# A change to a kernel

A Trainium2 kernel in raw Bass. Each change is traced through the code before it is run; then its result is given, and at the end why.

## The inputs

From the reference program:

~~~python
kernel_name = 'mk_conv_attn_hybrid_d2_conv_nchw128_r2_6cfd5d'
~~~

The reference program's inputs, by name, type and shape:

~~~text
x: float32 [2, 64, 32, 32]
L0_conv_Wq: float32 [64, 64]
L0_conv_bq: float32 [64]
L0_conv_Wk: float32 [64, 64]
L0_conv_bk: float32 [64]
L0_conv_Wv: float32 [64, 64]
L0_conv_bv: float32 [64]
L0_conv_Wo: float32 [64, 64]
L0_conv_bo: float32 [64]
L0_conv_gn_w: float32 [64]
L0_conv_gn_b: float32 [64]
L1_attn_v_matrix: float32 [4, 8, 1, 64, 64]
L1_attn_q_matrix: float32 [4, 8, 1, 64, 64]
L1_ffn_router_w: float32 [64, 8]
L1_ffn_router_b: float32 [8]
L1_ffn_expert_w: float32 [8, 64, 64]
L1_ffn_expert_b: float32 [8, 64]
~~~

## The kernel

This version passes the check below. Parts that the changes do not touch are left out, as marked.

~~~python
from contextlib import ExitStack
from concourse import mybir
ALU = mybir.AluOpType
ACT = mybir.ActivationFunctionType
AX_X = mybir.AxisListType.X
AX_XY = mybir.AxisListType.XY
AX_XYZ = mybir.AxisListType.XYZ
F32 = mybir.dt.float32
F32R = mybir.dt.float32r
BF16 = mybir.dt.bfloat16
U32 = mybir.dt.uint32
P = 128
B = 2
C = 64
N = 1024
H = 8
DH = C // H
NH = 512
HALVES = N // NH
TT = N // P
QB = 256
QT = QB // P
PP = H // 2
BLOCKS = [(b, pp, qh) for b in range(B) for pp in range(PP) for qh in range(HALVES)]
UNITS = TT * len(BLOCKS)
HT = NH // P
VW = 32
LAYERS = 4
NHEAD = 8
E = 8
SCALE = float(DH) ** -0.5
EPS = 1e-5
PARTS = 3
HG = 4
MAX_ROW = 96
SPLIT = 2
OPERAND_LOADS = 10
COMBOS = SPLIT * SPLIT
HEAD_AT = 64
TOP_ROW = COMBOS * DH
HALF_ROWS = 64
SCORE_ROWS = TOP_ROW + SPLIT
CHUNKS = (("q", 0), ("k", 0), ("k", 1), ("q", 1))
BY_POOL_CHUNK = 3
WARM_COLS = 256
SMALL_BANK = 3
TOGETHER = 2
RUNS = UNITS // TOGETHER
RUNS_OF = TT // TOGETHER
LEAD = TT + 2
CATCH_UP = (0, 1)
FILL_FROM = 7
FILL = 8
DIRECT = 2
NORM_LAG = 3
NORM_AFTER = 5
LAST = len(BLOCKS) - 1
ATTN_T_BANKS = (2, 0, 2)
ST_BANKS = (4, 5, 6)
WIDE_BANKS = (0, 2, 4)
WIDE_SMALL = 6
PV_BANK = 7
P_RING = 8
IN_REST = 11
PROJ_BANKS = (1, 3)
CEN_BANKS = (0, 2, 4, 5)
QUARTER = N // P // 4
LN1_ORDER = (2, 3, 0, 1)
PIECES = ((0, 4), (4, 6), (6, 8))
YT_BANKS = (6, 7, 0, 1)
GT_BANKS = (2, 5)
GB_BANKS = (3, 4, 0, 1, 5)
MOE_BANKS = (6, 7)
OUT_PIECES = ((0, NH), (NH, NH + QB), (NH + QB, N))
GB_LAG = 4
MOE = [(c, b, k) for c in range(2) for k in range(E // 2) for b in range(B)]
BY_POOL = [i for i in range(len(MOE)) if i % 3 == 1]
BY_DVE = [i for i in range(len(MOE)) if i not in BY_POOL]
SCALED = 6
def conv_attn_hybrid_kernel(nc, x, wqk, sel, wv, wo, cols, bv_row, vt, q_pairs, router, expw, expb, rb_row, consts, cbf, ones, out):
    with ExitStack() as ctx:
        def sb(name, shape, dt=F32):
            return ctx.enter_context(nc.sbuf_tensor(name, shape, dt))
        def sem(name):
            return ctx.enter_context(nc.semaphore(name))
        parts_dram = nc.dram_tensor("parts_scratch", (B, SPLIT, P, N), F32, kind="Internal").ap()
        psum = ctx.enter_context(nc.psum_tensor("psum", [P, 8, 512], F32))
# ... lines 88 to 126 left out
        probs = sb("probs", [P, P_RING, 2, NH])
        o_sb = sb("o_sb", [P, 2, QB])
# ... lines 129 to 174 left out
        names = (
            "warm w_rep_zero in_x0 in_x1 in_w in_cols in_eye in_wqk1 in_v in_c in_bv idle_ready eye_rep_ready tops_zero marks_ready w_rep_ready  fill_ready padded in_fill "
            "small_full rep_cols_ready rep_full rep_act rep_dve rep_pool first_row_in ident_r_ready v_out parts0 parts0_in parts1 in_rest zeroed_v v_ready qk_full v_full "
            "slot_full slot_free st_full st_done rden_ready normed last_full last_normed attn_t_full attn_t_copied pv_done o_copied out_written pool_chain max_split "
            "dve_chain proj_full crw_full crw_ready mean_ready mean_full dev_ready var_full "
            "aff_ready affine_done t1_ready cen1_full sq1_ready z_ready gram0_full zt_full zt_ready gv_full gv_act gv_dve "
            "m_full w_ready u_full u_ready tt_full tt_ready gram_full gram_ready attn2_full t2_ready cen2_full sq2_ready "
            "y_ready yt_full yt_ready logits_read delta_ready exp2_ready gate_zeroed gate_split gt_full "
            "gt0_ready var_ready root_ready rstd_ready gt1_ready gb_full gb_copied scaled_dve scaled_pool moe_done out_done expb_split").split()
        S = {n: sem(n) for n in names}
        ops_in = [sem(f"ops_in{slot}") for slot in range(B * PP)]
        mrow_in = [sem(f"mrow_in{i}") for i in range(2)]
        parts_out = [sem(f"parts_out{b}") for b in range(B)]
        def max_jobs(g):
            start = LEAD + TOGETHER * (g + sum(e < g for e in CATCH_UP))
            return [v for v in range(start, start + TOGETHER * (1 + (g in CATCH_UP))) if v < UNITS]
        def max_of(v):
            blk, k = divmod(v, TT)
            return blk, k // 2, 1 - k % 2
        def scores_of(g):
            a, b = TOGETHER * g, TOGETHER * g + 1
            return [(a, 0), (b, 0), (a, 1), (b, 1)] if max_jobs(g) else [(a, 0), (a, 1), (b, 0), (b, 1)]
        def block_of_rows(g):
            blk = (g + 3) // RUNS_OF
            return blk if (g + 3) % RUNS_OF == 0 and DIRECT <= blk <= LAST else None
        def block_of_output(g):
            blk = (g - 1) // RUNS_OF - 1
            return blk if (g - 1) % RUNS_OF == 0 and 0 <= blk < LAST else None
        ST_JOBS = [("max_r", 0, 0)]
        for g in range(RUNS):
            if max_jobs(g):
                ST_JOBS += [("scores", u, h) for u, h in scores_of(g)]
            else:
                ST_JOBS += [("unit", u, 0) for u in range(TOGETHER * g, TOGETHER * (g + 1))]
            if g == 0:
                ST_JOBS += [("qk", hf, 0) for hf in range(HALVES)]
            if g == RUNS_OF - 2:
                ST_JOBS.append(("max_r", 1, 0))
            if block_of_output(g) is not None:
                ST_JOBS.append(("out_t", block_of_output(g), 0))
            if block_of_rows(g) is not None:
                ST_JOBS.append(("max_t", block_of_rows(g), 0))
        st_index = {job: q for q, job in enumerate(ST_JOBS)}
        first_wide = min(n for kind, n, _ in ST_JOBS if kind == "unit")
        wide_at = st_index["unit", first_wide, 0]
        def st_banks(q):
            kind, n, _ = ST_JOBS[q]
            if kind == "unit":
                bank = WIDE_BANKS[(n - first_wide) % len(WIDE_BANKS)]
                return (bank, bank + 1)
            return (WIDE_SMALL if q > wide_at else ST_BANKS[q % len(ST_BANKS)],)
        def st_before(q):
            return max((p for p in range(q) if set(st_banks(p)) & set(st_banks(q))), default=-1)
        def exp_of(u, h):
            return st_index["unit", u, 0] if u >= first_wide else st_index["scores", u, h]
        block = ctx.enter_context(nc.Block())
        @block.sync
        def _(sp):
            sp.dma_start(x_sb[:, 0:NH], x[:, 0:NH]).then_inc(S["in_x0"], 16)
            sp.dma_start(wqk_sb[:, 0, :], wqk[:, 0, :]).then_inc(S["in_w"], 16)
            sp.dma_start(consts_sb[:, 0, :], consts[:, 0:P]).then_inc(S["in_eye"], 16)
            sp.dma_start(cols_sb[:], cols).then_inc(S["in_cols"], 16)
            sp.dma_start(x_sb[:, NH:], x[:, NH:]).then_inc(S["in_x1"], 16)
            sp.dma_start(wv_sb[:], wv).then_inc(S["in_v"], 16)
            sp.dma_start(bv_sb[:], bv_row).then_inc(S["in_bv"], 16)
            sp.dma_start(wqk_sb[:, 1, :], wqk[:, 1, :]).then_inc(S["in_wqk1"], 16)
            def ones_rows(b):
                sp.wait_ge(S["fill_ready"], 1)
                sp.wait_ge(S["padded"], 2 * (b + 1))
                slots = slice(1, PP) if b == 0 else slice(PP, B * PP)
                for i in range(2):
                    at = HEAD_AT * i + TOP_ROW
                    sp.dma_start(kop[at:at + SPLIT, slots, :].rearrange("p a (c n) -> p (a c) n", n=NH).bitcast(F32),
                                 fill[:, 0:1, :].broadcast_to([SPLIT, HALVES * (slots.stop - slots.start), NH])
                                 ).then_inc(S["in_fill"], 16)
            def store_parts(b):
                sp.wait_ge(S[f"parts{b}"], HALVES)
                for s in range(SPLIT):
                    sp.dma_start(parts_dram[b, s, :, :], part[s][:, b, :]).then_inc(parts_out[b], 16)
            def operands(slot):
                b, pp = divmod(slot, PP)
                sp.wait_ge(parts_out[b], 16 * SPLIT)
                rows = parts_dram[b].rearrange("s (d v) n -> (s d) v n", d=DH)
                for i in range(2):
                    q, k = 2 * pp + i, H + 2 * pp + i
                    for op, v, at, first, size in ((qop, q, 0, 0, 2 * DH), (kop, k, 0, 0, 2 * DH),
                                                   (qop, q, 2 * DH, 0, 2 * DH), (kop, k, 2 * DH, DH, DH),
                                                   (kop, k, 3 * DH, 0, DH)):
                        to = HEAD_AT * i + at
                        sp.dma_start(op[to:to + size, slot, :].bitcast(F32),
                                     rows[first:first + size, v, :]).then_inc(ops_in[slot], 16)
            def max_rows(i):
                b, pp, qh = BLOCKS[i]
                sp.wait_ge(S["st_done"], st_index["max_t", i, 0] + 1)
                for h in range(2):
                    at = HEAD_AT * h + TOP_ROW
                    sp.dma_start(qop[at:at + SPLIT, b * PP + pp, qh * NH:(qh + 1) * NH].bitcast(F32),
                                 max_row[h * SPLIT * HT:(h + 1) * SPLIT * HT, i % 2, :]).then_inc(mrow_in[i % 2], 16)
# ... lines 273 to 302 left out
            for n, (first, end) in enumerate(OUT_PIECES):
                sp.wait_ge(S["out_done"], n + 1)
                sp.dma_start(out[:, first:end], res[:, first:end]).then_inc(S["out_written"], 16)
            sp.wait_ge(S["out_written"], 16 * len(OUT_PIECES))
        @block.tensor
        def _(pe):
# ... lines 309 to 312 left out
            def rep_constants():
                pe.wait_ge(S["eye_rep_ready"], 4)
                pe.wait_ge(S["in_cols"], 16)
                for w in range(2):
                    last = nc.tensor.matmul(psum[:, SMALL_BANK, w:w + 1], eye_rep[:, w, :], cols_sb[:, 0:1],
                                            start=True, stop=True, skip_group_check=True)
                last.then_inc(S["small_full"], 1)
# ... lines 320 to 326 left out
            def queries_and_keys(b, hf, bank):
                return nc.tensor.matmul(psum[:, bank, :], wqk_sb[:, b, :], x_sb[:, hf * NH:(hf + 1) * NH],
                                        start=True, stop=True)
            def v_tiles(first):
                c = first // 4
                for t in range(first, first + 2):
                    last = nc.tensor.matmul(psum[:, 6 + c, (t % 4) * P:(t % 4 + 1) * P], x_sb[:, t * P:(t + 1) * P],
                                            wv_sb[:], start=True, stop=True, skip_group_check=True)
                if first % 4 == 2:
                    last.then_inc(S["v_full"], 1)
            def max_half(v, c):
                blk, t, h = max_of(v)
                b, pp, qh = BLOCKS[blk]
                at = slice(HEAD_AT * h, HEAD_AT * h + HALF_ROWS)
                if c == 0:
                    if v >= 2:
                        pe.wait_ge(S["slot_free"], v - 1)
                    if v == 0:
                        pe.wait_ge(S["rep_cols_ready"], 2)
                        pe.wait_ge(S["rep_dve"], 2)
                    if v == TT:
                        pe.wait_ge(S["rep_pool"], 1)
                    if v % (HALVES * TT) == 0 and blk:
                        pe.wait_ge(S["in_fill"], 32 * (b + 1))
                        pe.wait_ge(ops_in[b * PP + pp], 16 * OPERAND_LOADS)
                elif v == 0:
                    pe.wait_ge(S["rep_dve"], 3)
                last = nc.tensor.matmul(psum[:, 2 * (v % 2) + c, :],
                                        qop[at, b * PP + pp, qh * NH + t * P:qh * NH + (t + 1) * P],
                                        kop[at, b * PP + pp, c * NH:(c + 1) * NH], start=True, stop=True)
                if c == HALVES - 1:
                    last.then_inc(S["slot_full"], 1)
            def st_free(job):
                q = st_index[job]
                if st_before(q) >= 0:
                    pe.wait_ge(S["st_done"], st_before(q) + 1)
                return st_banks(q)[0]
            def scores(u, h):
                blk, mt = divmod(u, TT)
                b, pp, qh = BLOCKS[blk]
                if mt == 0:
                    if blk < DIRECT and h == 0:
                        pe.wait_ge(S["first_row_in"], blk + 1)
                    elif blk < DIRECT:
                        pe.wait_ge(S["st_done"], st_index["max_r", blk, 0] + 1)
                    else:
                        pe.wait_ge(mrow_in[blk % 2], 32 * ((blk - DIRECT) // 2 + 1))
                if u == 0 and h == 0:
                    pe.wait_ge(S["v_out"], 1)
                if u < first_wide:
                    bank = st_free(("scores", u, h))
                elif h == 0:
                    bank = st_free(("unit", u, 0))
                    if bank < 4:
                        pe.wait_ge(S["slot_free"], UNITS - (1 - bank // 2))
                else:
                    bank = st_banks(st_index["unit", u, 0])[1]
                at = slice(HEAD_AT * h, HEAD_AT * h + HALF_ROWS)
                last = nc.tensor.matmul(psum[:, bank, :], kop[at, b * PP + pp, mt * P:(mt + 1) * P],
                                        qop[at, b * PP + pp, qh * NH:(qh + 1) * NH],
                                        start=True, stop=True)
                if u < first_wide or h == 1:
                    last.then_inc(S["st_full"], 1)
            def rows_of_max(blk):
                pe.wait_ge(S["max_split"], blk + 1)
                bank = st_free(("max_r", blk, 0))
                for t in range(HT):
                    last = nc.tensor.matmul(psum[:, bank, t * P:(t + 1) * P], max_wide[:, t, :], ident_r[:],
                                            start=True, stop=True, skip_group_check=True)
                last.then_inc(S["st_full"], 1)
            def fill():
                for _ in range(FILL):
                    nc.tensor.matmul(psum[:, ST_BANKS[1], 0:P], idle[:, 0:P], idle[:],
                                     start=True, stop=True, skip_group_check=True)
            def maxima_to_rows(blk):
                pe.wait_ge(S["max_split"], blk + 1)
                bank = st_free(("max_t", blk, 0))
                nc.tensor.transpose(psum[0:SPLIT * 2 * HT, bank, 0:P], max_part[:, blk % 2, :, :, :].rearrange("p h s t -> p (h s t)"),
                                    ident).then_inc(S["st_full"], 1)
            def output_to_tokens(blk, bank):
                pe.wait_ge(S["o_copied"], blk + 1)
                for q in range(QT):
                    last = nc.tensor.transpose(psum[:, bank, q * P:(q + 1) * P],
                                               o_sb[:, blk % 2, q * P:(q + 1) * P], ident)
                return last
            def attn_to_channels(i):
                if i == 0:
                    pe.wait_ge(S["slot_free"], UNITS)
                    pe.wait_ge(S["normed"], LAST)
                else:
                    pe.wait_ge(S["last_normed"], 1)
                    pe.wait_ge(S["attn_t_copied"], i - 1)
                for q, tile in enumerate(range(*PIECES[i])):
                    last = nc.tensor.transpose(psum[:, ATTN_T_BANKS[i], q * P:(q + 1) * P], attn[:, tile, :, :], ident)
                last.then_inc(S["attn_t_full"], 1)
            def values(u):
                blk, mt = divmod(u, TT)
                b, pp, qh = BLOCKS[blk]
                pe.wait_ge(S["st_done"], max(exp_of(u, h) for h in range(2)) + 1)
                if mt == 0 and blk:
                    pe.wait_ge(S["o_copied"], blk)
                if u == 0:
                    pe.wait_ge(S["v_ready"], 1)
                for y in range(2):
                    for h in range(2):
                        j = 2 * y + h
                        last = nc.tensor.matmul(psum[j * VW:(j + 1) * VW, PV_BANK, 0:QB].rearrange("p (x n) -> p x n", x=2),
                                                v_aug[:, mt, b, 2 * pp + h, :],
                                                probs[:, u % P_RING, h, :].rearrange("p (x y n) -> p x y n", x=2, y=2)[:, :, y, :],
                                                start=mt == 0, stop=mt == TT - 1, skip_group_check=True)
                last.then_inc(S["pv_done"], 1)
            def keep_warm(n, bank):
                for _ in range(n):
                    nc.tensor.matmul(psum[:, bank, 0:WARM_COLS], ident_bf, cbf_sb[:, 1:1 + WARM_COLS // P, :],
                                     start=True, stop=True, skip_group_check=True)
            def project(i):
                first, end = PIECES[i]
                pe.wait_ge(S["attn_t_copied"], i + 1)
                if i == 0:
                    pe.wait_ge(S["in_rest"], 16 * IN_REST)
                    pe.wait_ge(S["in_c"], 16)
                nc.tensor.matmul(psum[:, PROJ_BANKS[first // 4], first % 4 * P:(first % 4 + end - first) * P], wo_sb[:],
                                 attn_t[:, first * P:end * P], start=True, stop=True,
                                 skip_group_check=True).then_inc(S["proj_full"], 1)
            for v in range(LEAD):
                if v in (2, 3):
                    hf = v - 2
                    pe.wait_ge(S["rep_dve"], hf + 1)
                    queries_and_keys(0, hf, 4 + hf).then_inc(S["qk_full"], 1)
                elif 4 <= v < 8:
                    if v == 4:
                        pe.wait_ge(S["in_v"], 16)
                        pe.wait_ge(S["rep_dve"], 3)
                    elif v == 6:
                        pe.wait_ge(S["rep_act"], len(CHUNKS) + 1)
                    v_tiles(2 * (v - 4))
                for c in range(HALVES):
                    max_half(v, c)
                if v == FILL_FROM:
                    pe.wait_ge(S["parts0_in"], 2 * HALVES)
                if FILL_FROM <= v < LEAD - 1:
                    fill()
            rows_of_max(0)
            for g in range(RUNS):
                s = scores_of(g)
                jobs = max_jobs(g)
                if jobs:
                    if g == 0:
                        max_half(jobs[0], 0)
                        max_half(jobs[0], 1)
                    scores(*s[0])
                    if g:
                        max_half(jobs[0], 0)
                    scores(*s[1])
                    if g:
                        max_half(jobs[0], 1)
                    if g:
                        values(TOGETHER * (g - 1))
                    max_half(jobs[1], 0)
                    scores(*s[2])
                    max_half(jobs[1], 1)
                    scores(*s[3])
                    if g == 0:
                        for hf, v in enumerate(jobs[2:]):
                            pe.wait_ge(S["in_wqk1"], 16)
                            queries_and_keys(1, hf, st_free(("qk", hf, 0))).then_inc(S["st_full"], 1)
                            for c in range(HALVES):
                                max_half(v, c)
                    else:
                        for c in range(HALVES):
                            for v in jobs[2:]:
                                max_half(v, c)
                else:
                    for u, h in s:
                        scores(u, h)
                if g == RUNS_OF - 2:
                    rows_of_max(1)
                if block_of_output(g) is not None:
                    blk = block_of_output(g)
                    output_to_tokens(blk, st_free(("out_t", blk, 0))).then_inc(S["st_full"], 1)
                if block_of_rows(g) is not None:
                    maxima_to_rows(block_of_rows(g))
                if g:
                    for u in range(TOGETHER * (g - 1) + bool(jobs), TOGETHER * g):
                        values(u)
            for u in range(UNITS - TOGETHER, UNITS):
                values(u)
            attn_to_channels(0)
            project(0)
            output_to_tokens(LAST, ATTN_T_BANKS[1]).then_inc(S["last_full"], 1)
            attn_to_channels(1)
            attn_to_channels(2)
            project(1)
            keep_warm(6, PV_BANK)
            project(2)
            nc.tensor.matmul(psum[:, 6, 0:B * E], centre, rw_sb[:], start=True, stop=True).then_inc(S["crw_full"], 1)
            keep_warm(10, PV_BANK)
            pe.wait_ge(S["mean_ready"], 1)
            nc.tensor.matmul(psum[:, 4, 0:1], neg_avg, mean_b[:], start=True, stop=True).then_inc(S["mean_full"], 1)
            keep_warm(7, PV_BANK)
            pe.wait_ge(S["dev_ready"], 1)
            nc.tensor.matmul(psum[:, 5, 0:1], avg, dev[:], start=True, stop=True).then_inc(S["var_full"], 1)
            keep_warm(22, PV_BANK)
            for n, i in enumerate(LN1_ORDER):
                pe.wait_ge(S["t1_ready"], n + 1)
                for t in range(QUARTER):
                    last = nc.tensor.matmul(psum[:, CEN_BANKS[i], t * P:(t + 1) * P],
                                            t1[:, (QUARTER * i + t) * P:(QUARTER * i + t + 1) * P], centre,
                                            start=True, stop=True, skip_group_check=True)
                last.then_inc(S["cen1_full"], 1)
            keep_warm(22, PV_BANK)
            for t in range(TT):
                pe.wait_ge(S["z_ready"], t // QUARTER + 1)
# ... lines 540 to 545 left out
            for l in range(LAYERS):
# ... lines 547 to 549 left out
                for b in range(B):
                    for odd in range(2):
                        last = nc.tensor.matmul(psum[odd * C:(odd + 1) * C, (7, 5)[b], 0:NHEAD // 2 * C],
                                                gram[:, b * C:(b + 1) * C], vt_sb[:, l, odd, :],
                                                start=True, stop=True, skip_group_check=True)
                    last.then_inc(S["gv_full"], 1)
                nc.tensor.matmul(psum[:, 4, 0:C], ident_n, eye2_sb[:], start=True, stop=False, skip_group_check=True)
                for b in range(B):
                    pe.wait_ge(S[("gv_act", "gv_dve")[b]], l + 1)
                    for k in range(NHEAD // 2):
                        last = nc.tensor.matmul(psum[b * C:(b + 1) * C, 4, 0:C], q_pair[:, l, k, :], gv[:, b, k, :],
                                                start=False, stop=k == NHEAD // 2 - 1, skip_group_check=True)
                last.then_inc(S["m_full"], 1)
                pe.wait_ge(S["w_ready"], l + 1)
                if l < LAYERS - 1:
                    nc.tensor.matmul(psum[:, 6, 0:P], gram[:], w_l[:], start=True, stop=True).then_inc(S["u_full"], 1)
                    nc.tensor.matmul(psum[:, 7, 0:P], w_l[:], tt_l[:] if l else ident,
                                     start=True, stop=True).then_inc(S["tt_full"], 1)
                    pe.wait_ge(S["u_ready"], l + 1)
# ... lines 569 to 577 left out
            for i in range(4):
                pe.wait_ge(S["t2_ready"], i // 2 + 1 if i < 3 else 3)
                for t in range(QUARTER * i, QUARTER * (i + 1)):
                    last = nc.tensor.matmul(cen2[:, t, 0:P + B * E], t2[:, t * P:(t + 1) * P], cen_rw[:],
# ... lines 582 to 616 left out
            def expert_bias(c):
                for s in range(3):
                    nc.tensor.matmul(psum[:, MOE_BANKS[c], :], expb_part[:, s, :],
                                     gate_t[:, c * NH:(c + 1) * NH], start=s == 0, stop=False,
                                     skip_group_check=True)
            def experts(first):
                pair = range(first, first + B)
                for r in pair:
                    if r in BY_DVE:
                        pe.wait_ge(S["scaled_dve"], BY_DVE.index(r) + 1)
                    else:
                        pe.wait_ge(S["scaled_pool"], BY_POOL.index(r) + 1)
                for r in pair:
                    c, b, k = MOE[r]
                    nc.tensor.matmul(psum[b * C:(b + 1) * C, MOE_BANKS[c], :], expw_sb[:, k, :],
                                     scaled[:, r % SCALED, :], start=False, stop=k == E // 2 - 1,
                                     skip_group_check=True).then_inc(S["moe_done"], 1)
            for i in range(0, len(MOE) + GB_LAG, B):
                if i < len(MOE):
# ... lines 636 to 643 left out
        def _(pool):
# ... lines 645 to 661 left out
            def pad(b):
                slots = slice(1, PP) if b == 0 else slice(PP, B * PP)
                for n, op in enumerate((qop, kop)):
                    nc.gpsimd.memset(op[:, slots, :].bitcast(U32), 0).then_inc(S["padded"], 1)
                    pool.wait_ge(S["padded"], 2 * b + n + 1)
# ... lines 667 to 682 left out
            def link(ins):
                chain[0] += 1
                ins.then_inc(S["pool_chain"], 1)
                pool.wait_ge(S["pool_chain"], chain[0])
            split_done = {}
            def split(first, parts, rest_, last_inc):
                link(nc.gpsimd.tensor_copy(parts[0], first))
                link(nc.gpsimd.tensor_tensor(rest_, first, parts[0], ALU.subtract))
                link(nc.gpsimd.tensor_copy(parts[1], rest_))
                nc.gpsimd.tensor_tensor(parts[2], rest_, parts[1], ALU.subtract).then_inc(S[last_inc], 1)
                split_done[last_inc] = split_done.get(last_inc, 0) + 1
                pool.wait_ge(S[last_inc], split_done[last_inc])
            def normalize(blk):
                b, pp, qh = BLOCKS[blk]
                pool.wait_ge(S["rden_ready"], blk + 1)
                dst = attn[:, qh * HT:(qh + 1) * HT, b, pp * 2 * DH:(pp + 1) * 2 * DH]
                nc.gpsimd.tensor_tensor(dst.rearrange("p t (h d) -> p t h d", h=2),
                                        o_tok[:, blk % 2, :, 0:DH].rearrange("p (t h) d -> p t h d", h=2),
                                        rden[:, blk % 2, :, :].rearrange("p t (h o) -> p t h o", o=1)
                                        .broadcast_to([P, HT, 2, DH]), ALU.mult).then_inc(S["normed"], 1)
            for blk in range(len(BLOCKS)):
# ... lines 704 to 707 left out
                if blk < DIRECT:
                    if blk:
                        pool.wait_ge(S["st_full"], st_index["max_r", blk - 1, 0] + 1)
                    value = negmax[:, i, :].rearrange("p (h t o) -> p h t o", h=2, o=1)
                    wide = max_wide[:].rearrange("p t (h a) -> p h t a", h=2)
# ... lines 713 to 716 left out
                else:
                    if blk >= DIRECT + 2:
                        pool.wait_ge(S["st_full"], st_index["max_t", blk - 2, 0] + 1)
                    value = negmax[:, i, :].rearrange("p (h t) -> p h t", h=2)
                    top, low = (max_part[:, i, :, k, :] for k in range(SPLIT))
# ... lines 722 to 727 left out
                for hf in range(HALVES if blk == 1 else 0):
                    at = slice(hf * NH, (hf + 1) * NH)
                    pool.wait_ge(S["st_done"], st_index["qk", hf, 0] + 1)
                    link(nc.gpsimd.tensor_copy(part[0][:, 1, at].bitcast(F32R), rest[:, 1, at]))
                    nc.gpsimd.tensor_tensor(part[1][:, 1, at].bitcast(F32R), rest[:, 1, at], part[0][:, 1, at],
# ... lines 733 to 736 left out
                if blk == 11:
                    pool.wait_ge(S["in_rest"], 16 * IN_REST)
                    split(expb_sb[:], [expb_part[:, s, :] for s in range(3)], expb_rest[:], "expb_split")
            for blk in range(len(BLOCKS) - NORM_LAG, LAST):
                normalize(blk)
            for n, i in enumerate(BY_POOL):
# ... lines 743 to 752 left out
        def _(act):
# ... lines 754 to 766 left out
                at = slice(hf * NH, (hf + 1) * NH)
                nc.scalar.activation(part[0][:, 0, at].bitcast(F32R), psum[:, 4 + hf, :], ACT.Identity,
                                     bias=cols_sb[:, 0:1]).then_inc(S["parts0_in"], 1)
                nc.scalar.activation(rest[:, 0, at], psum[:, 4 + hf, :], ACT.Identity,
                                     bias=cols_sb[:, 0:1]).then_inc(S["parts0_in"], 1)
            act.wait_ge(S["zeroed_v"], 1)
            for hf in range(2):
                act.wait_ge(S["v_full"], hf + 1)
                nc.scalar.activation(v_aug[:, 4 * hf:4 * hf + 4, :, :, 0:DH].rearrange("p t b h d -> p t (b h) d"),
                                     psum[:, 6 + hf, :].rearrange("p (t h d) -> p t h d", t=4, d=DH),
                                     ACT.Copy).then_inc(S["v_out"], 1)
            def copy_output(blk):
                act.wait_ge(S["pv_done"], TT * (blk + 1))
                if blk >= 2:
                    act.wait_ge(S["st_full"], st_index["out_t", blk - 2, 0] + 1)
                nc.scalar.activation(o_sb[:, blk % 2, :], psum[:, PV_BANK, 0:QB], ACT.Copy).then_inc(S["o_copied"], 1)
            for q, (kind, n, h) in enumerate(ST_JOBS):
                act.wait_ge(S["st_full"], q + 1)
                bank = st_banks(q)[0]
                if kind == "unit":
                    act.wait_ge(S["pv_done"], n - P_RING + 1)
                    last = nc.scalar.activation(probs[:, n % P_RING, :, :], psum[:, bank:bank + 2, :], ACT.Exp, scale=SCALE)
                elif kind == "scores":
                    if n >= P_RING:
                        act.wait_ge(S["pv_done"], n - P_RING + 1)
                    last = nc.scalar.activation(probs[:, n % P_RING, h, :], psum[:, bank, :], ACT.Exp, scale=SCALE)
                elif kind == "max_r":
                    b, pp, qh = BLOCKS[n]
                    for i in range(2):
                        at = HEAD_AT * i + TOP_ROW
                        last = nc.scalar.activation(qop[at:at + SPLIT, b * PP + pp, qh * NH:(qh + 1) * NH],
                                                    psum[at:at + SPLIT, bank, :], ACT.Copy)
                        if i == 0:
                            last.then_inc(S["first_row_in"], 1)
                elif kind == "max_t":
                    if n >= DIRECT + 2:
                        act.wait_ge(mrow_in[n % 2], 32 * ((n - DIRECT) // 2))
                    last = nc.scalar.activation(max_row[:, n % 2, :], psum[0:SPLIT * 2 * HT, bank, 0:P], ACT.Copy)
                elif kind == "qk":
                    last = nc.scalar.activation(rest[:, 1, n * NH:(n + 1) * NH], psum[:, bank, :], ACT.Identity,
                                                bias=cols_sb[:, 0:1])
                else:
                    if n >= 2:
                        act.wait_ge(S["normed"], n - 1)
                    last = nc.scalar.activation(o_tok[:, n % 2, :, :],
                                                psum[:, bank, 0:QT * P].rearrange("p (a v) -> p a v", v=VW)[:, :, 0:DH + 1],
                                                ACT.Copy)
                last.then_inc(S["st_done"], 1)
                if n % TOGETHER == 1 and (kind == "unit" or (kind == "scores" and h == 1)):
                    g = n // TOGETHER
                    if g >= RUNS_OF and g % RUNS_OF == 0:
                        copy_output(g // RUNS_OF - 1)
            copy_output(LAST)
            nc.scalar.activation(warm[:, 1:2], warm[:, 0:1], ACT.Sqrt).then_inc(S["warm"], 1)
            act.wait_ge(S["crw_full"], 1)
            nc.scalar.activation(cen_rw[:, P:], psum[:, 6, 0:B * E], ACT.Copy).then_inc(S["crw_ready"], 1)
            def roots(i, n):
                act.wait_ge(S["var_ready"], i + 1)
                nc.scalar.activation(root[:, 0:n], var_eps[:, 0:n], ACT.Sqrt).then_inc(S["root_ready"], 1)
            roots(0, 1)
            act.wait_ge(S["aff_ready"], 1)
            nc.scalar.activation(aff[:, 0:NH], psum[:, PROJ_BANKS[0], :], ACT.Identity,
                                 bias=shift[:], scale=gain[:]).then_inc(S["affine_done"], 1)
            for n, i in enumerate(LN1_ORDER):
                act.wait_ge(S["cen1_full"], n + 1)
                nc.scalar.activation(sq[:, QUARTER * i:QUARTER * (i + 1), :],
                                     psum[:, CEN_BANKS[i], 0:QUARTER * P].rearrange("p (t c) -> p t c", c=P),
                                     ACT.Square).then_inc(S["sq1_ready"], 1)
            roots(1, TT * B)
            for c in range(2):
                act.wait_ge(S["zt_full"], c + 1)
                nc.scalar.activation(z_t[:, c * NH:(c + 1) * NH], psum[:, PROJ_BANKS[c], :], ACT.Copy).then_inc(S["zt_ready"], 1)
            for l in range(LAYERS):
                act.wait_ge(S["gv_full"], 2 * l + 1)
                nc.scalar.activation(gv[:, 0, :, :],
                                     psum[:, 7, 0:NHEAD * C // 2].rearrange("p (j c) -> p j c", c=C),
                                     ACT.Copy).then_inc(S["gv_act"], 1)
                act.wait_ge(S["tt_full"], l + 1)
                nc.scalar.activation(tt_l[:] if l < LAYERS - 1 else tt_f[:], psum[:, 7, 0:P],
                                     ACT.Copy).then_inc(S["tt_ready"], 1)
            for i in range(4):
                act.wait_ge(S["cen2_full"], i + 1)
# ... lines 849 to 853 left out
            for t in range(TT):
# ... lines 855 to 857 left out
                for b in range(B):
                    nc.scalar.activation(y[:, t, b, :, :],
                                         cen2[:, t:t + 1, b * C:(b + 1) * C].broadcast_to([P, 2, C]), ACT.Copy,
                                         scale=rstd[:, t * B + b:t * B + b + 1]).then_inc(S["y_ready"], 1)
            for i in range(4):
                c, b = divmod(i, 2)
                act.wait_ge(S["yt_full"], i + 1)
                nc.scalar.activation(yt2[:, b, c * NH:(c + 1) * NH], psum[:, YT_BANKS[i], :],
                                     ACT.Copy).then_inc(S["yt_ready"], 1)
            act.wait_ge(S["gt_full"], 2)
            nc.scalar.activation(gate_t[:, NH:], psum[:, GT_BANKS[1], 0:NH // 2].bitcast(BF16),
                                 ACT.Copy).then_inc(S["gt1_ready"], 1)
            for n, i in enumerate(BY_POOL):
                act.wait_ge(S["gb_full"], i + 1)
                if n >= 2:
                    act.wait_ge(S["scaled_pool"], n - 1)
                nc.scalar.activation(gate_copy[:, n % 2, :], psum[:, GB_BANKS[i % len(GB_BANKS)], :],
                                     ACT.Copy).then_inc(S["gb_copied"], 1)
        @block.vector
        def _(dve):
            V = nc.vector
            chain = [0]
            def link(ins):
                chain[0] += 1
                ins.then_inc(S["dve_chain"], 1)
                dve.wait_ge(S["dve_chain"], chain[0])
# ... lines 884 to 917 left out
            def denominators(blk):
                dve.wait_ge(S["st_done"], st_index["out_t", blk, 0] + 1)
                if blk >= 2:
                    dve.wait_ge(S["normed"], blk - 1)
                V.reciprocal(rden[:, blk % 2, :, :].rearrange("p t h -> p (t h)"),
                             o_tok[:, blk % 2, :, DH]).then_inc(S["rden_ready"], 1)
# ... lines 924 to 936 left out
            def project_statistics(i):
                first, end = PIECES[i]
                dve.wait_ge(S["attn_t_full"], i + 1)
                V.tensor_copy(attn_t[:, first * P:end * P],
                              psum[:, ATTN_T_BANKS[i], 0:(end - first) * P]).then_inc(S["attn_t_copied"], 1)
                dve.wait_ge(S["proj_full"], i + 1)
                for n in range(first // QT, end // QT):
                    at = n * QB % NH
                    last = V.bn_stats(bn[:, n, :], psum[:, PROJ_BANKS[n * QB // NH], at:at + QB])
                link(last)
# ... lines 947 to 949 left out
            o = psum[:, ATTN_T_BANKS[1], 0:QT * P].rearrange("p (t h v) -> p t h v", t=HT, h=2)
            dve.wait_ge(S["normed"], LAST)
            link(V.reciprocal(rden[:, LAST % 2, :, :], o[:, :, :, DH]))
            V.tensor_tensor(attn[:, qh * HT:(qh + 1) * HT, b, pp * 2 * DH:(pp + 1) * 2 * DH]
# ... lines 954 to 966 left out
            def reciprocal_root(i, variance, scale, out, n):
                v, y0, w = var_eps[:, 0:n], root[:, 0:n], newton[:, 0:n]
                V.tensor_scalar(v, variance, scale, EPS, ALU.mult, ALU.add).then_inc(S["var_ready"], 1)
                dve.wait_ge(S["var_ready"], i + 1)
                dve.wait_ge(S["root_ready"], i + 1)
                link(V.reciprocal(y0, y0))
                link(V.tensor_tensor(w, y0, y0, ALU.mult))
                link(V.scalar_tensor_tensor(out=w, in0=w, scalar=-0.5, in1=v, op0=ALU.mult, op1=ALU.mult))
                return V.scalar_tensor_tensor(out=out, in0=w, scalar=1.5, in1=y0, op0=ALU.add, op1=ALU.mult)
# ... lines 976 to 981 left out
            def quarter(i):
                return slice(i * QB, (i + 1) * QB)
# ... lines 984 to 993 left out
            def token_rstd(norm):
                for n, i in enumerate(LN1_ORDER if norm == 1 else range(4)):
                    dve.wait_ge(S[f"sq{norm}_ready"], n + 1)
                    last = V.tensor_reduce(ssq[:, 4 * i:4 * i + 4],
                                           sq[:, QUARTER * i:QUARTER * (i + 1), :].rearrange("p t (b c) -> p (t b) c", b=B),
                                           AX_X, ALU.add)
                link(last)
                return reciprocal_root(norm, ssq[:], 1.0 / C, rstd[:], TT * B)
# ... lines 1002 to 1023 left out
            for first, size in ((0, NH), (NH, QB), (NH + QB, QB)):
                dve.wait_ge(S["attn2_full"], first // NH + 1)
                V.tensor_tensor(t2[:, first:first + size], psum[:, first // NH, first % NH:first % NH + size],
                                t1[:, first:first + size], ALU.add).then_inc(S["t2_ready"], 1)
            token_rstd(2).then_inc(S["rstd_ready"], 1)
            dve.wait_ge(S["rstd_ready"], 1)
            G8 = TT * B // 2
            def halves(step):
                for c in range(2):
                    dve.wait_ge(S["dve_chain"], chain[0] - 1)
                    chain[0] += 1
                    step(c).then_inc(S["dve_chain"], 1)
            def of(v, c):
                return v[:, c * G8:(c + 1) * G8]
            def over_e(v, c):
                return of(v, c).rearrange("p (a o) -> p a o", o=1).broadcast_to([P, G8, E])
            def over_tokens(v):
                return v[:].rearrange("p (o e) -> p o e", o=1).broadcast_to([P, G8, E])
# ... lines 1042 to 1048 left out
            def one_hot_of_largest(logits, largest, hot):
                halves(lambda c: V.tensor_reduce(of(largest, c), of(logits, c), AX_X, ALU.max))
                halves(lambda c: V.tensor_tensor(of(cand, c), of(logits, c), over_e(largest, c), ALU.is_equal))
                halves(lambda c: V.tensor_tensor(of(cand, c), of(cand, c), over_tokens(weight_sb), ALU.mult))
                halves(lambda c: V.tensor_reduce(of(pick, c), of(cand, c), AX_X, ALU.max))
                halves(lambda c: V.tensor_tensor(of(hot, c), over_tokens(weight_sb), over_e(pick, c), ALU.is_equal))
# ... lines 1055 to 1066 left out
            def by_tile(v, c):
                return of(v, c).rearrange("p (t b) e -> p t (b e)", b=B)
            def gp(s, c):
                return gate_part[:, c * TT // 2:(c + 1) * TT // 2, s * B * E:(s + 1) * B * E]
# ... lines 1071 to 1093 left out
def kernel(**inputs):
# ... lines 1095 to 1098 left out
    get = {k.removeprefix("L0_conv_").removeprefix("L1_"): np.asarray(v, f32) for k, v in inputs.items()}
    def diag(a, n=B):
        out = np.zeros((n * a.shape[0], n * a.shape[1]), a.dtype)
        for i in range(n):
            out[i * a.shape[0]:(i + 1) * a.shape[0], i * a.shape[1]:(i + 1) * a.shape[1]] = a
        return out
    x = get["x"].reshape(P, N)
    def by_channel(q, k):
        return np.stack([q, k]).reshape(2, H, DH, -1).transpose(2, 0, 1, 3).reshape(P, -1)
# ... lines 1108 to 1111 left out
    cols = np.stack([by_channel(get["bq"], get["bk"])[:, 0]] + [np.tile(get[n], B) for n in ("bo", "gn_w", "gn_b")], 1)
    bv_row = np.broadcast_to(np.tile(get["bv"], B), (P, P))
    v, q = get["attn_v_matrix"][:, :, 0], get["attn_q_matrix"][:, :, 0]
    by_parity = v.reshape(LAYERS, NHEAD // 2, 2, C, C)
    vt = np.tile(by_parity.transpose(4, 0, 2, 1, 3).reshape(C, LAYERS, 2, NHEAD // 2 * C), (B, 1, 1, 1))
# ... lines 1117 to 1120 left out
    expb[:3 * B * E] = np.tile(diag(get["ffn_expert_b"]), (3, 1))
# ... lines 1122 to 1126 left out
    consts = np.concatenate([eye, centre, -avg, avg, diag(np.ones((C, C), f32)), eye * (N * NHEAD),
                             np.broadcast_to(np.arange(E, 0, -1, dtype=f32), (P, E)), np.tile(np.eye(C, dtype=f32), (B, 1))], 1)
# ... lines 1129 to 1146 left out
    for name, a in dict(x=x, wqk=wqk, sel=take.astype(bf), wv=diag(get["Wv"].T.copy()), wo=diag(get["Wo"].T.copy()), cols=cols, bv_row=bv_row, vt=vt,
# ... lines 1148 to 1151 left out
        args.append(nc.dram_tensor(f"in_{name}", a.shape, mybir.dt.from_np(a.dtype), kind="ExternalInput").ap())
    args.append(nc.dram_tensor("out", (P, N), F32, kind="ExternalOutput").ap())
# ... lines 1154 to 1157 left out
~~~

## The check

Each version is built for the chip and then run in the instruction-level simulator with its race detector on. The run must end, and the outputs must be finite and agree with the reference within bounds. A version can fail by a data race, a semaphore race, a deadlock, NaN or inf, wrong values, a read of memory that it has not written, or a refusal by the build. The simulator fills memory that was never written with NaN and refuses most reads of bytes that still belong to an earlier tile. The race detector takes semaphore waits and drains, with what follows from them, as order. Queue order serves between TensorE's matmuls and transposes, except in the row-tile case below; on another engine it does not order a compute instruction's write after an earlier compute instruction's read, whatever the distance. It also counts as data races, when nothing orders them, two engines on one PSUM bank and 32-partition quadrant, reads included; two matmuls from different row tiles of one tiling mode into one bank and quadrant; and two Pool instructions in which different Q7 cores both read or both write the same 16 partitions, the cores being counted from each operand's start partition. A wait on an engine's compute instruction covers its earlier compute instructions. Most reads of SBUF or PSUM bytes last written under another tensor's name are refused, padding included.

## Change 1, to the kernel above

~~~diff
--- before.py
+++ after.py
@@ -47,6 +47,9 @@
 TOGETHER = 2
 RUNS = UNITS // TOGETHER
 RUNS_OF = TT // TOGETHER
+PAIRS_OF = 2 * TOGETHER
+PHASE = 3
+VALUES_LAG = 4
 LEAD = TT + 2
 CATCH_UP = (0, 1)
 FILL_FROM = 7
@@ -194,26 +197,42 @@
         def scores_of(g):
             a, b = TOGETHER * g, TOGETHER * g + 1
             return [(a, 0), (b, 0), (a, 1), (b, 1)] if max_jobs(g) else [(a, 0), (a, 1), (b, 0), (b, 1)]
-        def block_of_rows(g):
-            blk = (g + 3) // RUNS_OF
-            return blk if (g + 3) % RUNS_OF == 0 and DIRECT <= blk <= LAST else None
-        def block_of_output(g):
-            blk = (g - 1) // RUNS_OF - 1
-            return blk if (g - 1) % RUNS_OF == 0 and 0 <= blk < LAST else None
+        def ends_phase(p):
+            return p % PHASE == PHASE - 1
+        def half_units_after(p):
+            n = max(0, p - VALUES_LAG)
+            block_end = n - n % (2 * TT)
+            return block_end if block_end > max(0, p - PHASE - VALUES_LAG) else n
+        def phase_end_from(p):
+            return p + (PHASE - 1 - p) % PHASE
+        def pair_of_values(blk):
+            return phase_end_from(2 * TT * (blk + 1) + VALUES_LAG)
+        rows_at = {phase_end_from(PAIRS_OF * (RUNS_OF * blk - 3) + PAIRS_OF - 1): blk for blk in range(DIRECT, LAST + 1)}
+        output_at = {pair_of_values(blk) + 2 * PHASE: blk for blk in range(LAST)}
+        FIRST_WIDE = min(g for g in range(RUNS) if not max_jobs(g))
+        def small_jobs(p):
+            jobs = []
+            if p == phase_end_from(PAIRS_OF * (RUNS_OF - 1) - 1):
+                jobs.append(("max_r", 1, 0))
+            if p in output_at:
+                jobs.append(("out_t", output_at[p], 0))
+            if p in rows_at:
+                jobs.append(("max_t", rows_at[p], 0))
+            return jobs
         ST_JOBS = [("max_r", 0, 0)]
         for g in range(RUNS):
-            if max_jobs(g):
-                ST_JOBS += [("scores", u, h) for u, h in scores_of(g)]
-            else:
-                ST_JOBS += [("unit", u, 0) for u in range(TOGETHER * g, TOGETHER * (g + 1))]
+            for i in range(PAIRS_OF):
+                p = PAIRS_OF * g + i
+                if g < FIRST_WIDE:
+                    ST_JOBS.append(("scores", *scores_of(g)[i]))
+                elif i % 2:
+                    ST_JOBS.append(("unit", p // 2, 0))
+                if g >= FIRST_WIDE and i < PAIRS_OF - 1:
+                    continue
+                for e in range(PAIRS_OF * g, p + 1) if g >= FIRST_WIDE else (p,):
+                    ST_JOBS += small_jobs(e)
             if g == 0:
                 ST_JOBS += [("qk", hf, 0) for hf in range(HALVES)]
-            if g == RUNS_OF - 2:
-                ST_JOBS.append(("max_r", 1, 0))
-            if block_of_output(g) is not None:
-                ST_JOBS.append(("out_t", block_of_output(g), 0))
-            if block_of_rows(g) is not None:
-                ST_JOBS.append(("max_t", block_of_rows(g), 0))
         st_index = {job: q for q, job in enumerate(ST_JOBS)}
         first_wide = min(n for kind, n, _ in ST_JOBS if kind == "unit")
         wide_at = st_index["unit", first_wide, 0]
@@ -225,6 +244,13 @@
             return (WIDE_SMALL if q > wide_at else ST_BANKS[q % len(ST_BANKS)],)
         def st_before(q):
             return max((p for p in range(q) if set(st_banks(p)) & set(st_banks(q))), default=-1)
+        copies_behind = {}
+        for blk in range(LAST):
+            u, h = divmod(pair_of_values(blk), 2)
+            g = pair_of_values(blk) // PAIRS_OF
+            last_exp = (max(st_index["scores", *scores_of(g)[i]] for i in range(pair_of_values(blk) % PAIRS_OF + 1))
+                        if g < FIRST_WIDE else st_index["unit", TOGETHER * g + 1, 0])
+            copies_behind.setdefault(last_exp, []).append(blk)
         def exp_of(u, h):
             return st_index["unit", u, 0] if u >= first_wide else st_index["scores", u, h]
         block = ctx.enter_context(nc.Block())
@@ -419,9 +445,11 @@
                 for q, tile in enumerate(range(*PIECES[i])):
                     last = nc.tensor.transpose(psum[:, ATTN_T_BANKS[i], q * P:(q + 1) * P], attn[:, tile, :, :], ident)
                 last.then_inc(S["attn_t_full"], 1)
-            def values(u):
+            def values(u, first, end):
                 blk, mt = divmod(u, TT)
                 b, pp, qh = BLOCKS[blk]
+                n = (end - first) * P
+                at = first * P
                 pe.wait_ge(S["st_done"], max(exp_of(u, h) for h in range(2)) + 1)
                 if mt == 0 and blk:
                     pe.wait_ge(S["o_copied"], blk)
@@ -430,11 +458,32 @@
                 for y in range(2):
                     for h in range(2):
                         j = 2 * y + h
-                        last = nc.tensor.matmul(psum[j * VW:(j + 1) * VW, PV_BANK, 0:QB].rearrange("p (x n) -> p x n", x=2),
+                        last = nc.tensor.matmul(psum[j * VW:(j + 1) * VW, PV_BANK, at:at + n]
+                                                .rearrange("p (x n) -> p x n", x=end - first),
                                                 v_aug[:, mt, b, 2 * pp + h, :],
-                                                probs[:, u % P_RING, h, :].rearrange("p (x y n) -> p x y n", x=2, y=2)[:, :, y, :],
-                                                start=mt == 0, stop=mt == TT - 1, skip_group_check=True)
-                last.then_inc(S["pv_done"], 1)
+                                                probs[:, u % P_RING, h, :].rearrange("p (x y n) -> p x y n", x=2, y=2)[:, first:end, y, :],
+                                                start=mt == 0 and first == 0, stop=mt == TT - 1, skip_group_check=True)
+                if end == 2:
+                    last.then_inc(S["pv_done"], 1)
+            half_units = [0]
+            def values_until(n):
+                while half_units[0] < n:
+                    u, first = divmod(half_units[0], 2)
+                    end = 2 if first or half_units[0] + 2 <= n else 1
+                    values(u, first, end)
+                    half_units[0] += end - first
+            def small_work(p):
+                for kind, blk, _ in small_jobs(p):
+                    if kind == "max_r":
+                        rows_of_max(blk)
+                    elif kind == "max_t":
+                        maxima_to_rows(blk)
+                    else:
+                        output_to_tokens(blk, st_free((kind, blk, 0))).then_inc(S["st_full"], 1)
+            def after_pair(p):
+                small_work(p)
+                if ends_phase(p):
+                    values_until(half_units_after(p))
             def keep_warm(n, bank):
                 for _ in range(n):
                     nc.tensor.matmul(psum[:, bank, 0:WARM_COLS], ident_bf, cbf_sb[:, 1:1 + WARM_COLS // P, :],
@@ -470,6 +519,7 @@
             for g in range(RUNS):
                 s = scores_of(g)
                 jobs = max_jobs(g)
+                p = PAIRS_OF * g
                 if jobs:
                     if g == 0:
                         max_half(jobs[0], 0)
@@ -477,15 +527,17 @@
                     scores(*s[0])
                     if g:
                         max_half(jobs[0], 0)
+                    after_pair(p)
                     scores(*s[1])
                     if g:
                         max_half(jobs[0], 1)
-                    if g:
-                        values(TOGETHER * (g - 1))
+                    after_pair(p + 1)
                     max_half(jobs[1], 0)
                     scores(*s[2])
+                    after_pair(p + 2)
                     max_half(jobs[1], 1)
                     scores(*s[3])
+                    after_pair(p + 3)
                     if g == 0:
                         for hf, v in enumerate(jobs[2:]):
                             pe.wait_ge(S["in_wqk1"], 16)
@@ -499,18 +551,10 @@
                 else:
                     for u, h in s:
                         scores(u, h)
-                if g == RUNS_OF - 2:
-                    rows_of_max(1)
-                if block_of_output(g) is not None:
-                    blk = block_of_output(g)
-                    output_to_tokens(blk, st_free(("out_t", blk, 0))).then_inc(S["st_full"], 1)
-                if block_of_rows(g) is not None:
-                    maxima_to_rows(block_of_rows(g))
-                if g:
-                    for u in range(TOGETHER * (g - 1) + bool(jobs), TOGETHER * g):
-                        values(u)
-            for u in range(UNITS - TOGETHER, UNITS):
-                values(u)
+                    for i in range(PAIRS_OF):
+                        small_work(p + i)
+                    values_until(2 * TOGETHER * g)
+            values_until(2 * UNITS)
             attn_to_channels(0)
             project(0)
             output_to_tokens(LAST, ATTN_T_BANKS[1]).then_inc(S["last_full"], 1)
@@ -812,10 +856,8 @@
                                                 psum[:, bank, 0:QT * P].rearrange("p (a v) -> p a v", v=VW)[:, :, 0:DH + 1],
                                                 ACT.Copy)
                 last.then_inc(S["st_done"], 1)
-                if n % TOGETHER == 1 and (kind == "unit" or (kind == "scores" and h == 1)):
-                    g = n // TOGETHER
-                    if g >= RUNS_OF and g % RUNS_OF == 0:
-                        copy_output(g // RUNS_OF - 1)
+                for blk in copies_behind.get(q, ()):
+                    copy_output(blk)
             copy_output(LAST)
             nc.scalar.activation(warm[:, 1:2], warm[:, 0:1], ACT.Sqrt).then_inc(S["warm"], 1)
             act.wait_ge(S["crw_full"], 1)
~~~

### Trace

1. The diff, in order.
   - Constants: PAIRS_OF=4, PHASE=3, VALUES_LAG=4.
   - Job planning: `small_jobs(p)`, `rows_at` and `output_at` replace the per-run placement. ST_JOBS is rebuilt pair by pair, which moves `st_full`/`st_done` counts and the banks 4, 5, 6 of narrow jobs.
   - `copies_behind`: places `copy_output` on ScalarE (o_sb, bank 7, `o_copied`).
   - `values(u, first, end)`: half units of bank 7 columns, with `start` and `pv_done` altered.
   - `values_until`, `small_work`, `after_pair`: new TensorE order.
   - ScalarE loop: the run test is replaced by `copies_behind.get(q, ())`.

2. Base numbers. There are 16 blocks, UNITS=128, RUNS=64, RUNS_OF=4. `max_jobs(0)` is 10..13, `max_jobs(1)` is 14..17, and from g=2 they are 14+2g and 15+2g. g=56 gives 126 and 127, so FIRST_WIDE=57 and first_wide=114.

3. Does TensorE issue in ST_JOBS order?
   - g=0: max_r 0, pairs 0..3, then qk 0 and 1. TensorE runs `rows_of_max(0)`, each `scores` followed by `after_pair`, then qk.
   - p=11 is the only max_r 1 place: `phase_end_from(11)` is 11, the last pair of g=2, and `small_work` follows `scores(*s[3])`.
   - g≥57: i=1 gives unit 2g, i=3 gives unit 2g+1, then small jobs of 4g..4g+3. TensorE scores both units, then runs `small_work(p+i)`. The orders match.

4. Does every small job exist once?
   - `rows_at`: block 2 at `phase_end_from(23)`=23, block 15 at `phase_end_from(231)`=233 (g=58).
   - `output_at`: block 0 at 20+6=26, block 12 at 212+6=218, block 13 at 230+6=236, block 14 at 245+6=251, below 256.
   - Within a block, outputs fall at offset 10, 11 or 12 and rows at 7, 8 or 9, so no keys collide.
   - Block 15's row is needed at pair 240, after 233. Block 2's is needed at pair 32, after 23.

5. Is a half unit read before its exps are in reach? Unit 2g needs pairs 4g and 4g+2, and unit 2g+1 needs 4g+1 and 4g+3. After p the limit is p-4. Half unit 4g first runs at p≥4g+5, and 4g+2 at p≥4g+7. Both scores are already issued, and `pe.wait_ge(S["st_done"], max(...)+1)` orders the read.
   - Trips: p=2 gives 0. p=5 gives 1, so `values(0,0,1)`. p=8 gives 4, so `values(0,1,2)` and `values(1,0,2)`.

6. Are the PSUM bits right with halves? `start=mt == 0 and first == 0` runs for each j on its own quadrant. If end=1, it writes columns 0:128 and clears bits over the whole bank × quadrant. The later first=1 matmul has start False and meets clear bits at 128:256, so it overwrites. The Trainium skill (PSUM, Partial Sum Buffer) gives both facts: the clear covers the bank on the quadrants written, and a clear bit means overwrite. For mt>0 the bits of both halves are set and it adds. M is 32, so quadrants do not mix. The first half always precedes the second within a unit, because `half_units` only rises.

7. Shapes: output `at:at+n` with x=end-first gives [32, 1 or 2, 128]. The probs slice `[:, first:end, y, :]` gives [128, same, 128]. Column x*128+n still receives y-part x, as before. Both operands keep their memories. K is 128, so no row tiling arises.

8. `pv_done` rises only when end==2, once per unit. Its last matmul is behind the first half on the queue. ScalarE's ring wait `n - P_RING + 1` therefore still means units through n-8 are read completely.

9. Does the ring stall? Before a phase end, values reach at least about p-9 half units. Pair p concerns a unit near p/2, and the ring asks for 2n-14 half units with p at least 2n-2. TensorE needs only exps three jobs back before scores, and `values` needs older units. No cycle.

10. Block ends. For block 0, pair 20 has n=16, block_end=16 > 13, so it stops at 16. Block 1: pair 38 has n=34, block_end 32 > 31, stops at 32. At 41 n=37, block_end 32 is not above 34, so it runs on. ScalarE's `copy_output(0)` sits right behind pair 20's exp and waits `pv_done` 8, which TensorE issues after pair 20. The next values (p=23) wait `o_copied` 1. Small work ahead of values needs a bank no newer than pair p's own exp, which precedes the copy. Closed: no bank 7 overlap, no cycle.

11. Handover to wide. p=227 ends a phase: n=223, block_end 208 is not above 220, so 223. g=57 then scores 114 and 115, and `values_until(228)` finishes unit 111 and meets unit 112, which waits `o_copied` 14. `pair_of_values(13)`=230, so the copy is behind unit 115's exp; it needs `pv_done` 112, just issued, and out_t 11 at 203. Block 14: 245, g=61, behind unit 123. g=60 reached unit 119, so 120 `pv_done` are issued, and unit 120 waits `o_copied` 15. The exp of 123 needs 116, issued at g=59. No hang.

12. o_sb ring: copy of blk waits `st_full` of out_t blk-2, about 26 pairs earlier. `output_to_tokens` waits `o_copied` blk+1, whose copy lies 6 pairs earlier. In order.

13. Outputs now come one or two runs later. Can DVE or Pool be waiting too early? The calls of `denominators` and in-loop `normalize` are left out. The printed tail normalizes 13 and 14 after the loop, which fits a lag of 3, and NORM_AFTER=5 suggests tile 5. If so, block m-3's output, at pair 16m-20 at the latest, is the first pair of run 4m-5, whose max jobs are 8m+4 and 8m+5. The small job issues before 8m+5 and needs no slot that DVE holds. The slack is thin but positive; the call site itself stays unseen.

14. o_tok: out_t n waits `normed` n-1, so block n-2 must be normalized. On that lag this needs only max tiles issued around run 4n, while the output is at run 4n+6 or later. `max_row` keeps its `mrow_in` wait, and `max_part` its `max_t` wait.

15. Bank reuse: `st_before` is computed from the new list. Unit 114 uses banks 0/1 with slot_free 127, and 115 uses 2/3 with 128. Small jobs after wide_at use bank 6. Tail: `values_until(256)` waits the last exp, which clears banks 0 and 2. `normed` 15 follows ScalarE's read of out_t 14 in bank 6, before crw.

16. The starred subscript `st_index["scores", *...]` is valid in Python 3.11 and later. `u, h` there are unused. The removed helper functions have no printed use left.

17. Weighing: no printed line opens a fault. The riskiest new access is the first=1 matmul of mt=0 in bank 7 without start, closed by the first=0 start clearing the whole bank quadrant. The remaining doubt is the unseen DVE call site against the later outputs, a possible hang. The forecast is a pass.

Verdict before the run: it passes the check (chance of passing: 87 in 100).

### Result

The version passed the check.

## Why change 1 passed

A near version failed with a data race:

~~~text
PsumBankConflict: PSUM bank conflict (core 0): Activation READ(psum) and the earlier PE WRITE(psum) both use PSUM bank 7, partitions 0-31, and nothing orders them: the earlier instruction is PE instruction #270 and engine Activation is only synchronized with PE instructions through #269.
Prior Instruction I-618 :  PE Matmult wait:S[o_copied]>=1 out=[dt.float32@psum_set+3584:[[4096, 32], [1, 256]]] in=[dt.float32@probs_set:[[8192, 128], [256, 2], [1, 128]], dt.float32@v_aug_set+64:[[4096, 128], [1, 32]]] start_tensor_calc=True stop_tensor_calc=False tile_size=(128, 32) tile_position=(0, 0) 
[cut]
~~~

From that version to this one:

~~~diff
--- before.py
+++ after.py
@@ -64,5 +64,4 @@
 WIDE_SMALL = 6
 PV_BANK = 7
-PV_COLS = 256
 P_RING = 8
 IN_REST = 11
@@ -202,5 +201,7 @@
             return p % PHASE == PHASE - 1
         def half_units_after(p):
-            return max(0, p - VALUES_LAG)
+            n = max(0, p - VALUES_LAG)
+            block_end = n - n % (2 * TT)
+            return block_end if block_end > max(0, p - PHASE - VALUES_LAG) else n
         def phase_end_from(p):
             return p + (PHASE - 1 - p) % PHASE
@@ -449,8 +450,8 @@
                 b, pp, qh = BLOCKS[blk]
                 n = (end - first) * P
-                at = PV_COLS * (blk % 2) + first * P
+                at = first * P
                 pe.wait_ge(S["st_done"], max(exp_of(u, h) for h in range(2)) + 1)
-                if mt == 0 and blk >= 2:
-                    pe.wait_ge(S["o_copied"], blk - 1)
+                if mt == 0 and blk:
+                    pe.wait_ge(S["o_copied"], blk)
                 if u == 0:
                     pe.wait_ge(S["v_ready"], 1)
@@ -823,6 +824,5 @@
                 if blk >= 2:
                     act.wait_ge(S["st_full"], st_index["out_t", blk - 2, 0] + 1)
-                nc.scalar.activation(o_sb[:, blk % 2, :], psum[:, PV_BANK, PV_COLS * (blk % 2):PV_COLS * (blk % 2) + QB],
-                                     ACT.Copy).then_inc(S["o_copied"], 1)
+                nc.scalar.activation(o_sb[:, blk % 2, :], psum[:, PV_BANK, 0:QB], ACT.Copy).then_inc(S["o_copied"], 1)
             for q, (kind, n, h) in enumerate(ST_JOBS):
                 act.wait_ge(S["st_full"], q + 1)
~~~

The easiest place to break was bank 7 at a block boundary. ScalarE reads it in `copy_output(blk)` while TensorE is about to start the next block there.

The near version kept two blocks in one bank, at columns `PV_COLS * (blk % 2)`, and waited only for `o_copied` at `blk - 1`. At p=38 its limit was 34. After finishing unit 15 it therefore ran `values(16, 0, 2)` for block 2, waiting `o_copied>=1`. This fits the message: offset 3584 = 7·512, 256 columns, start set, position (0, 0). The reader is likely `copy_output(1)` on columns 256 to 511. Its `pv_done` wait of 16 ends at unit 15's last matmul, likely #269, and #270 follows unordered.

The rule comes from the message and from the Trainium skill's PSUM page: two engines on one bank and quadrant conflict even at disjoint columns. The page calls this a hardware error.

Here `pe.wait_ge(S["o_copied"], blk)` makes block 2 wait for 2, so the copy is complete first. In the other direction, the copy waits `pv_done` at `TT * (blk + 1)`. The `block_end` stop holds p=38 at 32, so TensorE reaches that wait three pairs later. It likely saves a stall; the wait supplies the order. The stop without the wait was not run.

The trace in hindsight. Step 10 decided it: stops at 16 and 32, then the `o_copied` wait before the next block. It covers the very place where the near version failed. Step 17 ranked the half-bank start flag higher; step 6 had closed that soundly.

Step 11 has one false number: "The exp of 123 needs 116, issued at g=59". At g=58 `values_until(232)` already completes 116 units; g=59 reaches 118. The order still holds.

Step 13 rested on left-out lines for the calls of `denominators` and `normalize`, and step 14 used the same guessed lag. The pass settles in the simulator that the later outputs cause no hang; it does not confirm the guessed call site.

To carry over. When a matmul schedule moves relative to the copy that empties its PSUM bank, check that the next block's first write waits for the previous copy by bank and quadrant. Separate column halves of one bank give no protection.
